# A change to a kernel

A Trainium2 kernel in raw Bass. Each change is traced through the code before it is run; then its result is given, and at the end why.

## The inputs

From the reference program:

~~~python
kernel_name = 'mk_decoder_preln_d1_seqx_r8_863f4c'
~~~

The reference program's inputs, by name, type and shape:

~~~text
x: float32 [64, 64, 128]
ctx_1024: float32 [64, 64, 128]
L0_attn_W_in: float32 [256, 128]
L0_attn_b_in: float32 [256]
L0_attn_W_s: float32 [128, 128]
L0_attn_b_s: float32 [128]
L0_attn_W_o: float32 [128, 128]
L0_attn_b_o: float32 [128]
L0_ffn_router_w: float32 [7, 128]
L0_ffn_routing_bias: float32 [7]
L0_ffn_sw1: float32 [352, 128]
L0_ffn_sw2: float32 [128, 352]
L0_ffn_sw3: float32 [352, 128]
L0_ffn_ew1: float32 [7, 352, 128]
L0_ffn_ew2: float32 [7, 128, 352]
L0_ffn_ew3: float32 [7, 352, 128]
~~~

## The kernel

This version passes the check below. Parts that the changes do not touch are left out, as marked.

~~~python
from contextlib import ExitStack
import numpy as np
import concourse.bass as bass
from concourse import mybir
F32 = mybir.dt.float32
F32R = mybir.dt.float32r
BF16 = mybir.dt.bfloat16
I32 = mybir.dt.int32
U32 = mybir.dt.uint32
ALU = mybir.AluOpType
ACT = mybir.ActivationFunctionType
AX_X = mybir.AxisListType.X
P = 128
NSEQ, T, D = 64, 64, 128
TOK = NSEQ * T
NT = TOK // P
CT = 4
NC = NT // CT
CW = CT * P
NE = 7
SH = NE
HID = 352
KC = 3
KW = [128, 128, HID - 256]
NS = (TOK - NE) // P + NE
NB4 = (NS + 2) // 4
ROW = D + 2
EPS = 1e-5
BIG = 1e30
class Track:
    def __init__(self, sem):
        self.sem, self.n = sem, 0
    def __call__(self, ins, by=1):
        self.n += by
        ins.then_inc(self.sem, by)
        return (self.sem, self.n)
def after(eng, *marks):
    for m in marks:
        if m is not None:
            eng.wait_ge(m[0], m[1])
def program(nc, x, ctx, ctxT, w_inT, b_in, w_sT, b_s, w_oT, b_o, router, r_bias, w13, w2, out):
    pe, dve, act, pool, sp = nc.tensor, nc.vector, nc.scalar, nc.gpsimd, nc.sync
    stack = ExitStack()
    with stack:
        def sem(name):
            return stack.enter_context(nc.semaphore(name))
        def sb(name, shape, dt=F32, at=stack):
            return at.enter_context(nc.sbuf_tensor(name, shape, dt))
        pe_done, dve_done, act_done, pool_done = (Track(sem(n)) for n in ("pe_done", "dve_done", "act_done", "pool_done"))
        bank = [stack.enter_context(nc.psum_tensor(f"bank{i}", [P, 512], F32)) for i in range(8)]
        def load(eng, dst, src, name):
            s = sem(name)
            eng.dma_start(dst, src).then_inc(s, 16)
            return (s, 16)
        def rows(ap):
            return ap.rearrange("b t d -> (b t) d").rearrange("(n p) d -> p n d", p=P)
        dist = nc.dram_tensor("dist", [NSEQ, T, T], F32, kind="Internal").ap()
        x3 = nc.dram_tensor("x3", [TOK, D], F32, kind="Internal").ap()
        routed = nc.dram_tensor("routed", [NS * P, ROW], F32, kind="Internal").ap()
        xr = sb("xr", [P, NT, D])
        w13_hi = sb("w13_hi", [P, NE + 1, 2 * HID], F32R)
        w13_lo = sb("w13_lo", [P, NE + 1, 2 * HID], F32R)
        w2_2 = sb("w2_2", [P, NE + 1, KC, 2, D], F32R)
        rt_2 = sb("rt_2", [P, 2, NE + 1], F32R)
# ... lines 65 to 70 left out
        BNR = 4
# ... lines 72 to 78 left out
        def fetch_table(func):
            act_done(act.activation(scratch[:, :], ident[0:1, 0:1], func))
            after(act, (act_done.sem, act_done.n))
# ... lines 82 to 90 left out
        rb = sb("rb", [P, NE])
# ... lines 92 to 99 left out
        w_sh = sb("w_sh", [P, NT])
        pos_i = sb("pos_i", [P, NT], I32)
        up_at = sb("up_at", [1, NB4 * 4 + 4], I32)
        down_at = sb("down_at", [1, NB4 * 4], I32)
# ... lines 104 to 118 left out
        def normalise(k, n, dst):
            return dve_done(dve.tensor_scalar(dst, xr[:, n, :], mvs[:, k, n, 0:1], rstds[:, k, n:n + 1], ALU.subtract, ALU.mult))
        with ExitStack() as st:
# ... lines 122 to 152 left out
            for c in range(NC):
                s = slice(c * CT, (c + 1) * CT)
                if c:
                    x_in.append(load(sp, xr[:, s, :], rows(x)[:, s, :], f"x_in{c}"))
                cn_in.append(load(sp, cn[:, s, :], rows(ctx)[:, s, :], f"cn_in{c}"))
                cT_in.append(load(sp, cT[:, c * CW:(c + 1) * CW], ctxT[:, c * CW:(c + 1) * CW], f"cT_in{c}"))
            m = pool_done(pool.memset(sel[:, :, :], 0.0))
            after(pool, m)
# ... lines 161 to 166 left out
            X_T, GATE, VAL, SV, OUT, S_T, BB, AB = bank
            hist = {}
            def old(name, c):
                return hist.get((name, c))
            def mark(name, c, m):
                hist[(name, c)] = m
                return m
# ... lines 174 to 263 left out
            def split_bias():
                m = pool_done(pool.memset(one[:, :], 1.0))
                after(act, m, m_bo)
                act_done(act.copy(one_r[:, :], one[:, :]))
                m = act_done(act.copy(bo_hi[:, :], bo[:, :]))
                after(dve, m, m_ident)
                m = dve_done(dve.tensor_tensor(bo_lo[:, :], bo[:, :], bo_hi[:, :].bitcast(F32), ALU.subtract))
                after(dve, m)
                m = dve_done(dve.tensor_scalar(bo_lo[:, :], bo_lo[:, :], ident[0:2, 1:2], None, ALU.mult))
                after(dve, m)
                return dve_done(dve.scalar_tensor_tensor(bo_2[:, :], bo_hi[:, :].bitcast(F32), ident[0:2, 0:1], bo_lo[:, :], ALU.mult, ALU.add))
# ... lines 275 to 284 left out
        m_rb = load(act, rb[:, :], r_bias.rearrange("(a e) -> a e", a=1).broadcast_to([P, NE]), "l_rb")
# ... lines 286 to 299 left out
        pool_done(pool.affine_select(out=tri[:, :], in_=tri[:, :], compare_op=ALU.is_gt, fill=0.0,
                                     base=0, pattern=[[1, P]], channel_multiplier=-1))
# ... lines 302 to 304 left out
        m_tri = pool_done(pool.memset(fill[:, ROW - 1:ROW].bitcast(I32), 1 << 20))
        loan = sb("loan", [P, NT, D])
        SLOTS = 3
        raw = loan[:, :, :].rearrange("p n d -> p (n d)")[:, 0:SLOTS * (2 * HID + KC * D)].rearrange("p (s w) -> p s w", s=SLOTS)
        with ExitStack() as st:
            BR = 8
            NB = T // BR
            MR = 16
            Q = NSEQ
# ... lines 314 to 316 left out
            R = sb("R", [Q, T + 1, T + 1], at=st)
# ... lines 318 to 322 left out
            F = sb("F", [Q, T, T + 1], BF16, at=st)
            dF = sb("dF", [Q, T, T], BF16, at=st)
            junk = sb("junk", [Q, T], BF16, at=st)
            W = sb("W", [Q, T + 1], at=st)
            Wd = sb("Wd", [Q, 2, 2, T], at=st)
            rt_raw = sb("rt_raw", [P, NE + 1], at=st)
# ... lines 329 to 348 left out
            m_fill = load(act, routed.rearrange("(k p) r -> p k r", p=P), fill[:, None, :].to_broadcast([P, NS, ROW]), "fill_out")
            row_dd = [m_dd[next(k for k, r in enumerate(blocks) if r.start <= i < r.stop)] for i in range(T)]
            raw_in, m_high, m_split = {}, {}, {}
            def fetch(e):
                slot_e = raw[:, e % SLOTS, :]
                after(sp, m_split.get(e + SLOTS))
                raw_in[e] = (load(sp, slot_e[:, 0:2 * HID], w13[:, e, :], f"w13_in{e}"),
                             load(sp, slot_e[:, 2 * HID:], w2[:, e, :, :].rearrange("p k d -> p (k d)"), f"w2_in{e}"))
            def parts_of(e):
                slot_e = raw[:, e % SLOTS, :]
                return ((slot_e[:, 0:2 * HID], w13_hi[:, e, :], w13_lo[:, e, :]),
                        (slot_e[:, 2 * HID:].rearrange("p (k d) -> p k d", k=KC), w2_2[:, e, :, 0, :], w2_2[:, e, :, 1, :]))
            def high_parts(e):
                after(act, *raw_in[e])
                m_high[e] = [act_done(act.copy(hi, a)) for a, hi, lo in parts_of(e)]
            def low_parts(e):
                for k, (a, hi, lo) in enumerate(parts_of(e)):
                    after(pool, m_high[e][k])
                    m_split[e] = pool_done(pool.tensor_tensor(lo, a, hi.bitcast(F32), ALU.subtract))
            for e in range(NE, NE - SLOTS, -1):
                fetch(e)
# ... lines 370 to 372 left out
            def column_of(k):
                r = slice(k * BR, (k + 1) * BR)
                qb = q[:, k % 2, :, :]
                after(pool, m_scan[r.stop - 1], m_w[k - 2] if k >= 2 else m_pads)
                m = pool_done(pool.tensor_tensor(qb, R[:, r, 1:], R[:, r, 0:T], ALU.subtract))
                after(act, m)
                m_sign[k] = act_done(act.activation(qb, qb, ACT.Sign))
            def column_end(k):
                r = slice(k * BR, (k + 1) * BR)
                after(pool, m_sign[k], m_pads)
                m_w[k] = pool_done(pool.tensor_tensor(w[:, r, :], four_less_1[0:Q, None, :].to_broadcast([Q, BR, T]), q[:, k % 2, :, :], ALU.subtract))
            def choose(i):
                after(dve, m_left[i], m_w[i // BR])
                m_v[i] = dve_done(dve.scalar_tensor_tensor(v[:, i, 1:], left[:, i, 1:], 0.0, w[:, i, :], ALU.is_equal, ALU.mult))
            def spread(k):
                r = slice(k * BR, (k + 1) * BR)
                after(dve, m_v[r.stop - 1])
                flat = [a[:, r, :].rearrange("q i j -> q (i j)") for a in (F, left, v)]
                m_F[k] = dve_done(dve.tensor_tensor_scan(*flat, 0.0, ALU.mult, ALU.add))
            def steps(k):
                r = slice(k * BR, (k + 1) * BR)
                after(pool, m_F[k])
                m_dF[k] = pool_done(pool.tensor_tensor(dF[:, r, :], F[:, r, 1:], F[:, r, 0:T], ALU.subtract))
            LAG = 16
            after(dve, m_pads)
            for i in range(T + LAG):
# ... lines 399 to 410 left out
                if i < T and i % BR == BR - 1:
                    column_of(i // BR)
                    column_end(i // BR)
                    if i // BR < SLOTS:
                        high_parts(NE - i // BR)
                if i >= LAG and (i - LAG) % BR == BR - 1:
                    spread((i - LAG) // BR)
                    steps((i - LAG) // BR)
            l = load(sp, rt_raw[:, :], router, "rt_in")
            after(act, l)
            m = act_done(act.copy(rt_2[:, 0, :], rt_raw[:, :]))
            after(pool, m)
            m_rt = pool_done(pool.tensor_tensor(rt_2[:, 1, :], rt_raw[:, :], rt_2[:, 0, :].bitcast(F32), ALU.subtract))
            for e in range(NE, -1, -1):
                low_parts(e)
                if e - SLOTS >= 0:
                    fetch(e - SLOTS)
                    high_parts(e - SLOTS)
# ... lines 429 to 436 left out
            WT = bank[0]
# ... lines 438 to 446 left out
        xT_hi = sb("xT_hi", [P, TOK], F32R)
        xT_lo = sb("xT_lo", [P, TOK], F32R)
# ... lines 449 to 456 left out
        ALIGN, X_T, LOGIT = bank[1:3], bank[6:8], bank[0]
# ... lines 458 to 463 left out
        def aligned(c):
# ... lines 465 to 488 left out
            for t in range(CT):
                n = c * CT + t
                m_n = act_done(act.activation(pay[:, n, 0:D], xr[:, n, :], ACT.Identity, bias=shift[:, n:n + 1], scale=rstds[:, 2, n:n + 1]))
            after(pe, m_n, old("xT_lo", c - 2))
            for t in range(CT):
# ... lines 494 to 497 left out
            m_hi = mark("xT_hi", c, act_done(act.copy(xT_hi[:, a], X_T[b][:, :])))
            after(dve, m_hi)
            m_lo = mark("xT_lo", c, dve_done(dve.tensor_tensor(xT_lo[:, a], X_T[b][:, :], xT_hi[:, a].bitcast(F32), ALU.subtract)))
            after(pe, m_lo, m_hi, m_rt)
            for t in range(CT):
                n = c * CT + t
                r = slice(n * P, (n + 1) * P)
                o = LOGIT[:, n * 2 * (NE + 1):(n + 1) * 2 * (NE + 1)]
                pe.matmul(o, xT_hi[:, r], rt_2[:, :, :], start=True, stop=False, skip_group_check=True)
                m = pe_done(pe.matmul(o[:, 0:NE + 1], xT_lo[:, r], rt_2[:, 0, :], start=False, stop=True, skip_group_check=True))
            mark("logit", c, m)
        under_way, started = [], 0
        while under_way or started < NC:
# ... lines 511 to 516 left out
        slot = sb("slot", [P, 4, 2])
        number = sb("number", [P, 4, 1])
        h_hi = sb("h_hi", [P, 2, KC, CW], F32R)
        h_lo = sb("h_lo", [P, 2, KC, CW], F32R)
        xs_hi = sb("xs_hi", [P, 2, P], F32R)
        xs_lo = sb("xs_lo", [P, 2, P], F32R)
        class Region:
            def __init__(self, a):
                self.flat, self.at = a[:, :, :].rearrange("p n d -> p (n d)"), 0
            def take(self, *shape, parts=P):
                n = int(np.prod(shape))
                a = self.flat[0:parts, self.at:self.at + n]
                self.at += n
                assert self.at <= NT * D
                names = " ".join("abc"[:len(shape)])
                return a.rearrange(f"p ({names}) -> p {names}", **dict(zip(names.split(), shape))) if len(shape) > 1 else a
        context_rows, router_rows = Region(cn), Region(loan)
        g = context_rows.take(2, CW)
        h32 = context_rows.take(KC, CW)
        y = context_rows.take(4, D)
        base_rows = context_rows.take(4, D)
        stage3_end = [(tr.sem, tr.n) for tr in (pe_done, dve_done, act_done)]
        for e in (pe, dve, act):
            after(e, *stage3_end)
        A, U, Y, HT = bank[2:5:2], bank[3:6:2], bank[6:8], bank[0:2]
        free = {}
        def three(o, lhs, rhs):
            (lh, ll), (rh, rl) = lhs, rhs
            return [(o, lh, rh), (o, lh, rl), (o, ll, rh)]
        def products(ps):
            for k, (o, l, r) in enumerate(ps):
                ins = pe.matmul(o, l, r, start=(k == 0), stop=(k == len(ps) - 1))
            return ins
        def down(o, pieces):
            for k, (hh, hl, w) in enumerate(pieces):
                pe.matmul(o, hh, w, start=(k == 0), stop=False, skip_group_check=True)
                ins = pe.matmul(o[:, 0:D], hl, w[:, 0:D], start=False, stop=(k == KC - 1), skip_group_check=True)
            return ins
        def shared(c):
            b = c % 2
            a = slice(c * CW, (c + 1) * CW)
            xT = (xT_hi[:, a], xT_lo[:, a])
            def up(k):
                kw, i = KW[k], (c * KC + k) % 2
                after(pe, m_split[SH], free.get(("U", i)))
                wa = slice(k * P, k * P + kw)
                wu = slice(HID + k * P, HID + k * P + kw)
                m_a = pe_done(products(three(A[i][0:kw, :], (w13_hi[:, SH, wa], w13_lo[:, SH, wa]), xT)))
                m_u = pe_done(products(three(U[i][0:kw, :], (w13_hi[:, SH, wu], w13_lo[:, SH, wu]), xT)))
                after(act, m_a, free.get(("g", i)))
                return m_u, act_done(act.activation(g[0:kw, i, :], A[i][0:kw, :], ACT.Silu))
            def multiply(k, m_u, m_g):
                kw, i = KW[k], (c * KC + k) % 2
                after(dve, m_g, m_u, free.get(("h32", k)))
                m = free[("U", i)] = free[("g", i)] = dve_done(dve.tensor_tensor(h32[0:kw, k, :], U[i][0:kw, :], g[0:kw, i, :], ALU.mult))
                after(act, m, free.get(("h", b)) if k == 0 else None)
                return act_done(act.copy(h_hi[0:kw, b, k, :], h32[0:kw, k, :]))
            def low_part(k, m_hi):
                kw, i = KW[k], (c * KC + k) % 2
                after(dve, m_hi)
                free[("h32", k)] = dve_done(dve.tensor_tensor(h_lo[0:kw, b, k, :], h32[0:kw, k, :], h_hi[0:kw, b, k, :].bitcast(F32), ALU.subtract))
                return free[("h32", k)]
            m_up = [None] * KC
            m_up[0] = up(0)
            yield
            m_up[1] = up(1)
            hi = multiply(0, *m_up[0])
            yield
            m_up[2] = up(2)
            hi, before = multiply(1, *m_up[1]), hi
            low_part(0, before)
            yield
            hi, before = multiply(2, *m_up[2]), hi
            low_part(1, before)
            yield
            m_lo = low_part(2, hi)
            yield
            after(pe, m_lo, free.get("Y"))
            for t in range(CT):
                r = slice(t * P, (t + 1) * P)
                yb = Y[t // 2][:, (t % 2) * 2 * D:(t % 2 + 1) * 2 * D]
                m = pe_done(down(yb, [(h_hi[0:KW[k], b, k, r], h_lo[0:KW[k], b, k, r], w2_2[0:KW[k], SH, k, :, :].rearrange("p a d -> p (a d)"))
                                      for k in range(KC)]))
            free[("h", b)] = m
            yield
            assert "m_ws" in done
            after(dve, m, done["m_ws"])
            ms = []
            for part in range(2):
                for t in range(CT):
                    n = c * CT + t
                    if part:
                        after(dve, ms[t])
                    yb = Y[t // 2][:, (2 * (t % 2) + part) * D:(2 * (t % 2) + part + 1) * D]
                    m = dve_done(dve.scalar_tensor_tensor(xr[:, n, :], yb, w_sh[:, n:n + 1], xr[:, n, :], ALU.mult, ALU.add))
                    ms.append(m)
            free["Y"] = m
            mark("x3", c, m)
        x3_out = []
        def store_x3():
            while old("x3", len(x3_out)):
                c = len(x3_out)
                after(sp, old("x3", c))
                s = slice(c * CT, (c + 1) * CT)
                x3_out.append(load(sp, x3.rearrange("(n p) d -> p n d", p=P)[:, s, :], xr[:, s, :], f"x3_out{c}"))
        done = {}
        shared_run = {"next": 0, "rounds": 0, "under_way": []}
        def shared_round():
            r = shared_run
            if r["rounds"] % KC == 0 and r["next"] < NC:
                r["under_way"].append(shared(r["next"]))
                r["next"] += 1
            r["under_way"] = [gen for gen in r["under_way"][::-1] if next(gen, "end") != "end"][::-1]
            r["rounds"] += 1
            return r["under_way"] or r["next"] < NC
        lg, pr, oh, key, t1 = (router_rows.take(NT, NE) for _ in range(5))
        cnt, incl, base, lt = (router_rows.take(NE, NT) for _ in range(4))
# ... lines 634 to 636 left out
        ekf = router_rows.take(NS, parts=1)
        oh_b = sb("oh_b", [P, NT, NE], BF16)
        RANK, COUNT = bank[1], bank[1][:, 256:512]
        steps_done = [0]
        after(dve, old("logit", NC - 1), m_rb, m_split[0])
        lgp = LOGIT[:, :].rearrange("p (n a e) -> p n a e", a=2, e=NE + 1)[:, :, :, 0:NE]
        def chain(ins):
            m = dve_done(ins)
            steps_done[0] += 1
            if steps_done[0] in ROUNDS_AT:
                shared_round()
            after(dve, m)
            return m
        ROUNDS_AT = (6, 9, 12, 15, 18, 21, 24)
        def over_e(a):
            return a[:, :, None].to_broadcast([P, NT, NE])
        chain(dve.tensor_tensor(lg[:, :, :], lgp[:, :, 0, :], rb[:, None, :].to_broadcast([P, NT, NE]), ALU.add))
        chain(dve.tensor_tensor(lg[:, :, :], lgp[:, :, 1, :], lg[:, :, :], ALU.add))
        m = chain(dve.tensor_scalar(lg[:, :, :], lg[:, :, :], -50.0, 50.0, ALU.max, ALU.min))
        after(act, m)
        m = act_done(act.activation(pr[:, :, :], lg[:, :, :], ACT.Sigmoid))
# ... lines 658 to 689 left out
        m_pos = chain(dve.tensor_copy(pos_i[:, :], pos[:, :]))
        chain(dve.tensor_tensor(ekc[:, :, :], ends[0:1, None, 0:NE - 1].to_broadcast([1, NS, NE - 1]),
                                iota_f[0:1, 0:NS, None].to_broadcast([1, NS, NE - 1]), ALU.is_le))
        chain(dve.tensor_reduce(ekf[:, :], ekc[:, :, :], AX_X, ALU.add))
        chain(dve.tensor_scalar(up_at[:, 0:NS], ekf[:, :], float(2 * HID), None, ALU.mult))
        m_ek = chain(dve.tensor_scalar(down_at[:, 2:NS + 2], ekf[:, :], float(KC * 2 * D), None, ALU.mult))
        s_put = sem("s_put")
        after(pool, m_pos, m_fill, m_id)
        for n in range(NT):
            pool.indirect_dma_start(routed, bass.IndirectOffsetOnAxis(ap=pos_i[:, n:n + 1], axis=0), pay[:, n, :], None,
                                    bounds_check=NS * P - 1).then_inc(s_put, 16)
        m_put = (s_put, NT * 16)
        store_x3()
        after(sp, m_put)
        m_meta = load(sp, meta[:, :, :], routed.rearrange("(k p) r -> p k r", p=P)[:, :, D:], "meta_in")
        s_x, s_xh, s_xl, s_a, s_u, s_g, s_h, s_t, s_hh, s_hl, s_y, s_ys, s_rn, s_y1 = (sem("tile_" + n) for n in
            ("x", "x_hi", "x_lo", "a", "u", "silu", "h", "hT", "hT_hi", "hT_lo", "y", "y_out", "row_no", "y_part"))
        s_xi = [sem("tile_in0"), sem("tile_in1")]
        s_o = [sem(f"tile_put{k}") for k in range(4)]
        s_b = [sem(f"tile_base{k}") for k in range(4)]
        X = [hb[:, CW - P:] for hb in HT]
        out_rows = out.rearrange("b t d -> (b t) d")
        def cols(start, n):
            return slice(start, start + n) if isinstance(start, int) else bass.ds(start, n)
        meta_flat = meta[:, :, :].rearrange("p k r -> p (k r)")
        def x_load(k, i, again):
            if again:
                sp.wait_ge(s_x, k - 1)
            sp.dma_start(xs[:, i, :], routed[cols(k * P, P), 0:D]).then_inc(s_xi[i], 16)
        def x_turn(k, i, pair):
            pe.wait_ge(s_xi[i], (pair + 1) * 16)
            pe.transpose(X[1 - i], xs[:, i, :], ident[:, :]).then_inc(s_x, 1)
        w13_flat_hi = w13_hi[:, :, :].rearrange("p e h -> p (e h)")
        w13_flat_lo = w13_lo[:, :, :].rearrange("p e h -> p (e h)")
        w2_flat = w2_2[:, :, :, :, :].rearrange("p e k a d -> p (e k a d)")
        def x_high(k, i):
            act.wait_ge(s_x, k + 1)
            act.copy(xs_hi[:, i, :], X[1 - i]).then_inc(s_xh, 1)
        def x_low(k, i):
            dve.wait_ge(s_xh, k + 1)
            dve.tensor_tensor(xs_lo[:, i, :], X[1 - i], xs_hi[:, i, :].bitcast(F32), ALU.subtract).then_inc(s_xl, 1)
        def routed_step(s, j4, pair, do, blk=None):
            i = j4 % 2
            j = 1 - i
            if "up" in do:
                base = expert_at(up_reg[j4], 2 * HID)
                pe.wait_ge(s_xl, s + 1)
                if "up again" in do:
                    pe.wait_ge(s_h, s - 1)
                xT = (xs_hi[:, i, :], xs_lo[:, i, :])
                for o, off, sg in ((A[i], 0, s_a), (U[i], HID, s_u)):
                    hi = w13_flat_hi[:, bass.ds(base + off, HID)]
                    lo = w13_flat_lo[:, bass.ds(base + off, HID)]
                    products(three(o[:, 0:HID], xT, (hi, lo))).then_inc(sg, 1)
            if j4 == 0:
                pe.load(down_reg, down_at[0:1, cols(s, 4)])
            if j4 == 3:
                pe.load(up_reg, up_at[0:1, cols(s + 1, 4)])
            if "turn" in do:
                if "turn again" in do:
                    pe.wait_ge(s_hl, s - 2)
            if "x" in do:
                x_turn(s + 2, i, pair + 1)
            if "turn" in do:
                pe.wait_ge(s_h, s)
                for k in range(KC):
                    ins = pe.transpose(HT[j][0:KW[k], k * P:(k + 1) * P], g[:, j, k * P:k * P + KW[k]], ident[:, :])
                ins.then_inc(s_t, 1)
            if "down" in do:
                base = expert_at(down_reg[j4], KC * 2 * D)
                pe.wait_ge(s_hl, s - 1)
                if "down again" in do:
                    pe.wait_ge(s_ys, s - 3)
                down(Y[i][:, 0:2 * D], [(h_hi[0:KW[k], i, k, 0:P], h_lo[0:KW[k], i, k, 0:P], w2_flat[0:KW[k], bass.ds(base + k * 2 * D, 2 * D)])
                                        for k in range(KC)]).then_inc(s_y, 1)
            if "up" in do:
                act.wait_ge(s_a, s + 1)
                if "up again" in do:
                    act.wait_ge(s_t, s - 1)
                act.activation(g[:, i, 0:HID], A[i][:, 0:HID], ACT.Silu).then_inc(s_g, 1)
                dve.wait_ge(s_u, s + 1)
                dve.wait_ge(s_g, s + 1)
                dve.tensor_tensor(g[:, i, 0:HID], U[i][:, 0:HID], g[:, i, 0:HID], ALU.mult).then_inc(s_h, 1)
            if "turn" in do:
                act.wait_ge(s_t, s)
            if "x" in do:
                x_high(s + 2, i)
                if "turn" not in do:
                    x_low(s + 2, i)
            if "turn" in do:
                if "turn again" in do:
                    act.wait_ge(s_y, s - 2)
                act.copy(h_hi[:, j, 0:2, 0:P], HT[j][:, 0:2 * P].rearrange("p (k t) -> p k t", k=2)).then_inc(s_hh, 1)
                act.copy(h_hi[0:KW[2], j, 2, 0:P], HT[j][0:KW[2], 2 * P:3 * P]).then_inc(s_hh, 1)
                dve.wait_ge(s_hh, s * 2)
                if "x" in do:
                    x_low(s + 2, i)
                dve.tensor_tensor(h_lo[:, j, 0:2, 0:P], HT[j][:, 0:2 * P].rearrange("p (k t) -> p k t", k=2),
                                  h_hi[:, j, 0:2, 0:P].bitcast(F32), ALU.subtract)
                dve.tensor_tensor(h_lo[0:KW[2], j, 2, 0:P], HT[j][0:KW[2], 2 * P:3 * P],
                                  h_hi[0:KW[2], j, 2, 0:P].bitcast(F32), ALU.subtract).then_inc(s_hl, 1)
            if "down" in do:
                dve.wait_ge(s_rn, s - 1)
                dve.wait_ge(s_y, s - 1)
                k4 = (j4 - 2) % 4
                weight = slot[:, k4, 0:1]
                turns = (s - 2) // 4 + 1 if isinstance(s, int) else blk if j4 < 2 else blk + 1
                dve.wait_ge(s_b[k4], turns * 16)
                if "put again" in do:
                    dve.wait_ge(s_o[k4], turns * 16 - 16)
                dve.scalar_tensor_tensor(y[:, k4, :], Y[i][:, 0:D], weight, base_rows[:, k4, :], ALU.mult, ALU.add).then_inc(s_y1, 1)
                dve.tensor_copy(number[:, k4, :], meta_flat[:, cols((s - 2) * 2 + 1, 1)])
            if "up" in do:
                dve.tensor_copy(slot[:, j4, :], meta_flat[:, cols(s * 2, 2)]).then_inc(s_rn, 1)
                if isinstance(s, int):
                    pool.wait_ge(s_rn, s + 1)
                else:
                    pool.wait_ge(s_rn, slot_due)
                    pool.reg_add(slot_due, slot_due, 1)
                pool.indirect_dma_start(base_rows[:, j4, :], None, x3, bass.IndirectOffsetOnAxis(ap=slot[:, j4, 1:2].bitcast(U32), axis=0),
                                        bounds_check=TOK - 1, oob_is_err=False).then_inc(s_b[j4], 16)
            if "down" in do:
                dve.wait_ge(s_y1, s - 1)
                dve.scalar_tensor_tensor(y[:, k4, :], Y[i][:, D:2 * D], weight, y[:, k4, :], ALU.mult, ALU.add).then_inc(s_ys, 1)
                if isinstance(s, int):
                    pool.wait_ge(s_ys, s - 1)
                else:
                    pool.wait_ge(s_ys, y_due)
                    pool.reg_add(y_due, y_due, 1)
                pool.indirect_dma_start(out_rows, bass.IndirectOffsetOnAxis(ap=number[:, k4, :].bitcast(U32), axis=0),
                                        y[:, k4, :], None, bounds_check=TOK - 1, oob_is_err=False).then_inc(s_o[k4], 16)
            if "load" in do:
                x_load(s + 4, i, True)
# ... lines 823 to 828 left out
        after(pe, m_ek, m_pos)
        for k in range(2):
            x_turn(k, k, 0)
            x_high(k, k)
            x_low(k, k)
            x_load(k + 2, k, True)
        while shared_round():
            pass
# ... lines 837 to 839 left out
        slot_due = pool.alloc_register("slot_due")
        y_due = pool.alloc_register("y_due")
        up_reg = [pe.alloc_register(f"up_expert{k}") for k in range(4)]
        down_reg = [pe.alloc_register(f"down_expert{k}") for k in range(4)]
        def expert_at(reg, step):
            return pe.snap(reg, min_val=0, max_val=(NE - 1) * step)
        def parts(s):
            has = {"up": s < NS, "up again": 2 <= s, "turn": 1 <= s <= NS, "turn again": 3 <= s, "down": 2 <= s,
                   "down again": 4 <= s, "put again": 6 <= s, "x": s + 2 < NS, "load": s + 4 < NS}
            return {k for k, yes in has.items() if yes}
        pe.load(up_reg, up_at[0:1, 0:4])
        last_use = {0: [free[(n, i)] for n in ("U", "g") for i in range(2)],
                    1: [free[("h", i)] for i in range(2)],
                    2: [free["Y"]]}
        FIRST = 2
# ... lines 855 to 858 left out
        END = (NS - 4) // 4
# ... lines 860 to 867 left out
_OUTS = [((64, 64, 128), "float32")]
def kernel(**inputs):
# ... lines 870 to 876 left out
    w2 = _np.concatenate([g["ffn_ew2"], g["ffn_sw2"][None]])
    w13 = _np.concatenate([w1, w3], axis=1).transpose(2, 0, 1)
# ... lines 879 to 881 left out
    rt = _np.zeros((D, NE + 1), g["ffn_router_w"].dtype)
# ... lines 883 to 891 left out
    for name, a in args_np.items():
        a = _np.ascontiguousarray(a)
        arrays[f"in_{name}"] = a
        args.append(nc.dram_tensor(f"in_{name}", a.shape, _mybir.dt.from_np(a.dtype), kind="ExternalInput").ap())
    args.append(nc.dram_tensor("out_0", (64, 64, 128), _mybir.dt.float32, kind="ExternalOutput").ap())
# ... lines 897 to 900 left out
~~~

## The check

Each version is built for the chip and then run in the instruction-level simulator with its race detector on. The run must end, and the outputs must be finite and agree with the reference within bounds. A version can fail by a data race, a semaphore race, a deadlock, NaN or inf, wrong values, a read of memory that it has not written, or a refusal by the build. The simulator fills memory that was never written with NaN and refuses most reads of bytes that still belong to an earlier tile. The race detector takes semaphore waits and drains, with what follows from them, as order. Queue order serves between TensorE's matmuls and transposes, except in the row-tile case below; on another engine it does not order a compute instruction's write after an earlier compute instruction's read, whatever the distance. It also counts as data races, when nothing orders them, two engines on one PSUM bank and 32-partition quadrant, reads included; two matmuls from different row tiles of one tiling mode into one bank and quadrant; and two Pool instructions in which different Q7 cores both read or both write the same 16 partitions, the cores being counted from each operand's start partition. A wait on an engine's compute instruction covers its earlier compute instructions. Most reads of SBUF or PSUM bytes last written under another tensor's name are refused, padding included.

## Change 1, to the kernel above

~~~diff
--- before.py
+++ after.py
@@ -58,10 +58,9 @@
         x3 = nc.dram_tensor("x3", [TOK, D], F32, kind="Internal").ap()
         routed = nc.dram_tensor("routed", [NS * P, ROW], F32, kind="Internal").ap()
         xr = sb("xr", [P, NT, D])
-        w13_hi = sb("w13_hi", [P, NE + 1, 2 * HID], F32R)
-        w13_lo = sb("w13_lo", [P, NE + 1, 2 * HID], F32R)
-        w2_2 = sb("w2_2", [P, NE + 1, KC, 2, D], F32R)
-        rt_2 = sb("rt_2", [P, 2, NE + 1], F32R)
+        w13_sb = sb("w13_sb", [P, NE + 1, 2 * HID])
+        w2_sb = sb("w2_sb", [P, NE + 1, KC, D])
+        rt = sb("rt", [P, NE + 1])
         ident = sb("ident", [P, P])
         iota_i = sb("iota_i", [P, P], I32)
         iota_f = sb("iota_f", [P, P])
@@ -156,6 +155,9 @@
                     x_in.append(load(sp, xr[:, s, :], rows(x)[:, s, :], f"x_in{c}"))
                 cn_in.append(load(sp, cn[:, s, :], rows(ctx)[:, s, :], f"cn_in{c}"))
                 cT_in.append(load(sp, cT[:, c * CW:(c + 1) * CW], ctxT[:, c * CW:(c + 1) * CW], f"cT_in{c}"))
+            m_rt = load(sp, rt[:, :], router, "rt_in")
+            m_w13 = {e: load(sp, w13_sb[:, e, :], w13[:, e, :], f"w13_in{e}") for e in range(NE, -1, -1)}
+            m_w2 = {e: load(sp, w2_sb[:, e, :, :], w2[:, e, :, :], f"w2_in{e}") for e in range(NE, -1, -1)}
             m = pool_done(pool.memset(sel[:, :, :], 0.0))
             after(pool, m)
             m_sel = pool_done(pool.affine_select(out=sel[:, :, :], in_=sel[:, :, :], compare_op=ALU.not_equal, fill=1.0,
@@ -304,8 +306,6 @@
         after(pool, m3)
         m_tri = pool_done(pool.memset(fill[:, ROW - 1:ROW].bitcast(I32), 1 << 20))
         loan = sb("loan", [P, NT, D])
-        SLOTS = 3
-        raw = loan[:, :, :].rearrange("p n d -> p (n d)")[:, 0:SLOTS * (2 * HID + KC * D)].rearrange("p (s w) -> p s w", s=SLOTS)
         with ExitStack() as st:
             BR = 8
             NB = T // BR
@@ -325,7 +325,6 @@
             junk = sb("junk", [Q, T], BF16, at=st)
             W = sb("W", [Q, T + 1], at=st)
             Wd = sb("Wd", [Q, 2, 2, T], at=st)
-            rt_raw = sb("rt_raw", [P, NE + 1], at=st)
             fetch_table(ACT.Sqrt)
             after(sp, *m_dist, *stage1_end)
             blocks = [slice(0, 4), slice(4, 16), slice(16, 40), slice(40, 64)]
@@ -348,25 +347,6 @@
             after(act, m_tri)
             m_fill = load(act, routed.rearrange("(k p) r -> p k r", p=P), fill[:, None, :].to_broadcast([P, NS, ROW]), "fill_out")
             row_dd = [m_dd[next(k for k, r in enumerate(blocks) if r.start <= i < r.stop)] for i in range(T)]
-            raw_in, m_high, m_split = {}, {}, {}
-            def fetch(e):
-                slot_e = raw[:, e % SLOTS, :]
-                after(sp, m_split.get(e + SLOTS))
-                raw_in[e] = (load(sp, slot_e[:, 0:2 * HID], w13[:, e, :], f"w13_in{e}"),
-                             load(sp, slot_e[:, 2 * HID:], w2[:, e, :, :].rearrange("p k d -> p (k d)"), f"w2_in{e}"))
-            def parts_of(e):
-                slot_e = raw[:, e % SLOTS, :]
-                return ((slot_e[:, 0:2 * HID], w13_hi[:, e, :], w13_lo[:, e, :]),
-                        (slot_e[:, 2 * HID:].rearrange("p (k d) -> p k d", k=KC), w2_2[:, e, :, 0, :], w2_2[:, e, :, 1, :]))
-            def high_parts(e):
-                after(act, *raw_in[e])
-                m_high[e] = [act_done(act.copy(hi, a)) for a, hi, lo in parts_of(e)]
-            def low_parts(e):
-                for k, (a, hi, lo) in enumerate(parts_of(e)):
-                    after(pool, m_high[e][k])
-                    m_split[e] = pool_done(pool.tensor_tensor(lo, a, hi.bitcast(F32), ALU.subtract))
-            for e in range(NE, NE - SLOTS, -1):
-                fetch(e)
             m_scan, m_min, m_left = [None] * T, [None] * T, [None] * T
             m_sign = [None] * NB
             m_w, m_F, m_dF, m_v = [None] * NB, [None] * NB, [None] * NB, [None] * T
@@ -411,21 +391,9 @@
                 if i < T and i % BR == BR - 1:
                     column_of(i // BR)
                     column_end(i // BR)
-                    if i // BR < SLOTS:
-                        high_parts(NE - i // BR)
                 if i >= LAG and (i - LAG) % BR == BR - 1:
                     spread((i - LAG) // BR)
                     steps((i - LAG) // BR)
-            l = load(sp, rt_raw[:, :], router, "rt_in")
-            after(act, l)
-            m = act_done(act.copy(rt_2[:, 0, :], rt_raw[:, :]))
-            after(pool, m)
-            m_rt = pool_done(pool.tensor_tensor(rt_2[:, 1, :], rt_raw[:, :], rt_2[:, 0, :].bitcast(F32), ALU.subtract))
-            for e in range(NE, -1, -1):
-                low_parts(e)
-                if e - SLOTS >= 0:
-                    fetch(e - SLOTS)
-                    high_parts(e - SLOTS)
             m = None
             for i in range(T - 1, 0, -1):
                 after(dve, m, m_dF[i // BR], m_iota, m_pads)
@@ -444,8 +412,7 @@
             m_bounds = dve_done(dve.tensor_scalar(bounds[T:P, :, :], wt[T:P, :, :, 1], 0.25, float(T), ALU.mult, ALU.add))
             stage2_end = [(t.sem, t.n) for t in (pe_done, dve_done, act_done, pool_done)]
         mk = sb("mk", [P, 2, CT, P])
-        xT_hi = sb("xT_hi", [P, TOK], F32R)
-        xT_lo = sb("xT_lo", [P, TOK], F32R)
+        xT = sb("xT", [P, TOK])
         pay = sb("pay", [P, NT, ROW])
         middle = sb("middle", [P, NT])
         reach = sb("reach", [P, NT])
@@ -489,22 +456,17 @@
             for t in range(CT):
                 n = c * CT + t
                 m_n = act_done(act.activation(pay[:, n, 0:D], xr[:, n, :], ACT.Identity, bias=shift[:, n:n + 1], scale=rstds[:, 2, n:n + 1]))
-            after(pe, m_n, old("xT_lo", c - 2))
+            after(pe, m_n, old("xT", c - 2))
             for t in range(CT):
                 m = pe_done(pe.transpose(X_T[b][:, t * P:(t + 1) * P], pay[:, c * CT + t, 0:D], ident[:, :]))
             yield
             a = slice(c * CW, (c + 1) * CW)
             after(act, m)
-            m_hi = mark("xT_hi", c, act_done(act.copy(xT_hi[:, a], X_T[b][:, :])))
-            after(dve, m_hi)
-            m_lo = mark("xT_lo", c, dve_done(dve.tensor_tensor(xT_lo[:, a], X_T[b][:, :], xT_hi[:, a].bitcast(F32), ALU.subtract)))
-            after(pe, m_lo, m_hi, m_rt)
+            m_xT = mark("xT", c, act_done(act.copy(xT[:, a], X_T[b][:, :])))
+            after(pe, m_xT, m_rt)
             for t in range(CT):
                 n = c * CT + t
-                r = slice(n * P, (n + 1) * P)
-                o = LOGIT[:, n * 2 * (NE + 1):(n + 1) * 2 * (NE + 1)]
-                pe.matmul(o, xT_hi[:, r], rt_2[:, :, :], start=True, stop=False, skip_group_check=True)
-                m = pe_done(pe.matmul(o[:, 0:NE + 1], xT_lo[:, r], rt_2[:, 0, :], start=False, stop=True, skip_group_check=True))
+                m = pe_done(pe.matmul(LOGIT[:, n * (NE + 1):(n + 1) * (NE + 1)], xT[:, n * P:(n + 1) * P], rt[:, :], start=True, stop=True))
             mark("logit", c, m)
         under_way, started = [], 0
         while under_way or started < NC:
@@ -516,10 +478,8 @@
         meta = sb("meta", [P, NS, 2])
         slot = sb("slot", [P, 4, 2])
         number = sb("number", [P, 4, 1])
-        h_hi = sb("h_hi", [P, 2, KC, CW], F32R)
-        h_lo = sb("h_lo", [P, 2, KC, CW], F32R)
-        xs_hi = sb("xs_hi", [P, 2, P], F32R)
-        xs_lo = sb("xs_lo", [P, 2, P], F32R)
+        h = sb("h_ffn", [P, 2, KC, CW])
+        xsT = sb("xsT", [P, 2, P])
         class Region:
             def __init__(self, a):
                 self.flat, self.at = a[:, :, :].rearrange("p n d -> p (n d)"), 0
@@ -532,7 +492,6 @@
                 return a.rearrange(f"p ({names}) -> p {names}", **dict(zip(names.split(), shape))) if len(shape) > 1 else a
         context_rows, router_rows = Region(cn), Region(loan)
         g = context_rows.take(2, CW)
-        h32 = context_rows.take(KC, CW)
         y = context_rows.take(4, D)
         base_rows = context_rows.take(4, D)
         stage3_end = [(tr.sem, tr.n) for tr in (pe_done, dve_done, act_done)]
@@ -540,77 +499,51 @@
             after(e, *stage3_end)
         A, U, Y, HT = bank[2:5:2], bank[3:6:2], bank[6:8], bank[0:2]
         free = {}
-        def three(o, lhs, rhs):
-            (lh, ll), (rh, rl) = lhs, rhs
-            return [(o, lh, rh), (o, lh, rl), (o, ll, rh)]
-        def products(ps):
-            for k, (o, l, r) in enumerate(ps):
-                ins = pe.matmul(o, l, r, start=(k == 0), stop=(k == len(ps) - 1))
-            return ins
         def down(o, pieces):
-            for k, (hh, hl, w) in enumerate(pieces):
-                pe.matmul(o, hh, w, start=(k == 0), stop=False, skip_group_check=True)
-                ins = pe.matmul(o[:, 0:D], hl, w[:, 0:D], start=False, stop=(k == KC - 1), skip_group_check=True)
+            for k, (hk, w) in enumerate(pieces):
+                ins = pe.matmul(o, hk, w, start=(k == 0), stop=(k == KC - 1), skip_group_check=True)
             return ins
         def shared(c):
             b = c % 2
-            a = slice(c * CW, (c + 1) * CW)
-            xT = (xT_hi[:, a], xT_lo[:, a])
+            xc = xT[:, c * CW:(c + 1) * CW]
+            yb = Y[b]
             def up(k):
                 kw, i = KW[k], (c * KC + k) % 2
-                after(pe, m_split[SH], free.get(("U", i)))
+                after(pe, m_w13[SH], free.get(("U", i)))
                 wa = slice(k * P, k * P + kw)
                 wu = slice(HID + k * P, HID + k * P + kw)
-                m_a = pe_done(products(three(A[i][0:kw, :], (w13_hi[:, SH, wa], w13_lo[:, SH, wa]), xT)))
-                m_u = pe_done(products(three(U[i][0:kw, :], (w13_hi[:, SH, wu], w13_lo[:, SH, wu]), xT)))
+                m_a = pe_done(pe.matmul(A[i][0:kw, :], w13_sb[:, SH, wa], xc, start=True, stop=True))
+                m_u = pe_done(pe.matmul(U[i][0:kw, :], w13_sb[:, SH, wu], xc, start=True, stop=True))
                 after(act, m_a, free.get(("g", i)))
                 return m_u, act_done(act.activation(g[0:kw, i, :], A[i][0:kw, :], ACT.Silu))
             def multiply(k, m_u, m_g):
                 kw, i = KW[k], (c * KC + k) % 2
-                after(dve, m_g, m_u, free.get(("h32", k)))
-                m = free[("U", i)] = free[("g", i)] = dve_done(dve.tensor_tensor(h32[0:kw, k, :], U[i][0:kw, :], g[0:kw, i, :], ALU.mult))
-                after(act, m, free.get(("h", b)) if k == 0 else None)
-                return act_done(act.copy(h_hi[0:kw, b, k, :], h32[0:kw, k, :]))
-            def low_part(k, m_hi):
-                kw, i = KW[k], (c * KC + k) % 2
-                after(dve, m_hi)
-                free[("h32", k)] = dve_done(dve.tensor_tensor(h_lo[0:kw, b, k, :], h32[0:kw, k, :], h_hi[0:kw, b, k, :].bitcast(F32), ALU.subtract))
-                return free[("h32", k)]
+                after(dve, m_g, m_u, free.get(("h", b)) if k == 0 else None)
+                m = free[("U", i)] = free[("g", i)] = dve_done(dve.tensor_tensor(h[0:kw, b, k, :], U[i][0:kw, :], g[0:kw, i, :], ALU.mult))
+                return m
             m_up = [None] * KC
             m_up[0] = up(0)
             yield
             m_up[1] = up(1)
-            hi = multiply(0, *m_up[0])
+            multiply(0, *m_up[0])
             yield
             m_up[2] = up(2)
-            hi, before = multiply(1, *m_up[1]), hi
-            low_part(0, before)
+            multiply(1, *m_up[1])
             yield
-            hi, before = multiply(2, *m_up[2]), hi
-            low_part(1, before)
+            m_h = multiply(2, *m_up[2])
             yield
-            m_lo = low_part(2, hi)
-            yield
-            after(pe, m_lo, free.get("Y"))
+            after(pe, m_h, m_w2[SH], free.get(("Y", b)))
             for t in range(CT):
                 r = slice(t * P, (t + 1) * P)
-                yb = Y[t // 2][:, (t % 2) * 2 * D:(t % 2 + 1) * 2 * D]
-                m = pe_done(down(yb, [(h_hi[0:KW[k], b, k, r], h_lo[0:KW[k], b, k, r], w2_2[0:KW[k], SH, k, :, :].rearrange("p a d -> p (a d)"))
-                                      for k in range(KC)]))
+                m = pe_done(down(yb[:, t * D:(t + 1) * D], [(h[0:KW[k], b, k, r], w2_sb[0:KW[k], SH, k, :]) for k in range(KC)]))
             free[("h", b)] = m
             yield
             assert "m_ws" in done
             after(dve, m, done["m_ws"])
-            ms = []
-            for part in range(2):
-                for t in range(CT):
-                    n = c * CT + t
-                    if part:
-                        after(dve, ms[t])
-                    yb = Y[t // 2][:, (2 * (t % 2) + part) * D:(2 * (t % 2) + part + 1) * D]
-                    m = dve_done(dve.scalar_tensor_tensor(xr[:, n, :], yb, w_sh[:, n:n + 1], xr[:, n, :], ALU.mult, ALU.add))
-                    ms.append(m)
-            free["Y"] = m
+            for t in range(CT):
+                n = c * CT + t
+                m = dve_done(dve.scalar_tensor_tensor(xr[:, n, :], yb[:, t * D:(t + 1) * D], w_sh[:, n:n + 1], xr[:, n, :], ALU.mult, ALU.add))
+            free[("Y", b)] = m
             mark("x3", c, m)
         x3_out = []
         def store_x3():
@@ -638,8 +571,8 @@
         oh_b = sb("oh_b", [P, NT, NE], BF16)
         RANK, COUNT = bank[1], bank[1][:, 256:512]
         steps_done = [0]
-        after(dve, old("logit", NC - 1), m_rb, m_split[0])
-        lgp = LOGIT[:, :].rearrange("p (n a e) -> p n a e", a=2, e=NE + 1)[:, :, :, 0:NE]
+        after(dve, old("logit", NC - 1), m_rb)
+        lgp = LOGIT[:, 0:NT * (NE + 1)].rearrange("p (n e) -> p n e", e=NE + 1)[:, :, 0:NE]
         def chain(ins):
             m = dve_done(ins)
             steps_done[0] += 1
@@ -647,11 +580,10 @@
                 shared_round()
             after(dve, m)
             return m
-        ROUNDS_AT = (6, 9, 12, 15, 18, 21, 24)
+        ROUNDS_AT = (5, 8, 11, 14, 17, 20, 23)
         def over_e(a):
             return a[:, :, None].to_broadcast([P, NT, NE])
-        chain(dve.tensor_tensor(lg[:, :, :], lgp[:, :, 0, :], rb[:, None, :].to_broadcast([P, NT, NE]), ALU.add))
-        chain(dve.tensor_tensor(lg[:, :, :], lgp[:, :, 1, :], lg[:, :, :], ALU.add))
+        chain(dve.tensor_tensor(lg[:, :, :], lgp, rb[:, None, :].to_broadcast([P, NT, NE]), ALU.add))
         m = chain(dve.tensor_scalar(lg[:, :, :], lg[:, :, :], -50.0, 50.0, ALU.max, ALU.min))
         after(act, m)
         m = act_done(act.activation(pr[:, :, :], lg[:, :, :], ACT.Sigmoid))
@@ -692,7 +624,7 @@
                                 iota_f[0:1, 0:NS, None].to_broadcast([1, NS, NE - 1]), ALU.is_le))
         chain(dve.tensor_reduce(ekf[:, :], ekc[:, :, :], AX_X, ALU.add))
         chain(dve.tensor_scalar(up_at[:, 0:NS], ekf[:, :], float(2 * HID), None, ALU.mult))
-        m_ek = chain(dve.tensor_scalar(down_at[:, 2:NS + 2], ekf[:, :], float(KC * 2 * D), None, ALU.mult))
+        m_ek = chain(dve.tensor_scalar(down_at[:, 2:NS + 2], ekf[:, :], float(KC * D), None, ALU.mult))
         s_put = sem("s_put")
         after(pool, m_pos, m_fill, m_id)
         for n in range(NT):
@@ -702,8 +634,8 @@
         store_x3()
         after(sp, m_put)
         m_meta = load(sp, meta[:, :, :], routed.rearrange("(k p) r -> p k r", p=P)[:, :, D:], "meta_in")
-        s_x, s_xh, s_xl, s_a, s_u, s_g, s_h, s_t, s_hh, s_hl, s_y, s_ys, s_rn, s_y1 = (sem("tile_" + n) for n in
-            ("x", "x_hi", "x_lo", "a", "u", "silu", "h", "hT", "hT_hi", "hT_lo", "y", "y_out", "row_no", "y_part"))
+        s_x, s_xT, s_a, s_u, s_g, s_h, s_t, s_hT, s_y, s_ys, s_rn = (sem("tile_" + n) for n in
+            ("x", "xT", "a", "u", "silu", "h", "turned", "hT", "y", "y_out", "row_no"))
         s_xi = [sem("tile_in0"), sem("tile_in1")]
         s_o = [sem(f"tile_put{k}") for k in range(4)]
         s_b = [sem(f"tile_base{k}") for k in range(4)]
@@ -719,35 +651,28 @@
         def x_turn(k, i, pair):
             pe.wait_ge(s_xi[i], (pair + 1) * 16)
             pe.transpose(X[1 - i], xs[:, i, :], ident[:, :]).then_inc(s_x, 1)
-        w13_flat_hi = w13_hi[:, :, :].rearrange("p e h -> p (e h)")
-        w13_flat_lo = w13_lo[:, :, :].rearrange("p e h -> p (e h)")
-        w2_flat = w2_2[:, :, :, :, :].rearrange("p e k a d -> p (e k a d)")
-        def x_high(k, i):
+        w13_flat = w13_sb[:, :, :].rearrange("p e h -> p (e h)")
+        w2_flat = w2_sb[:, :, :, :].rearrange("p e k d -> p (e k d)")
+        def x_copy(k, i):
             act.wait_ge(s_x, k + 1)
-            act.copy(xs_hi[:, i, :], X[1 - i]).then_inc(s_xh, 1)
-        def x_low(k, i):
-            dve.wait_ge(s_xh, k + 1)
-            dve.tensor_tensor(xs_lo[:, i, :], X[1 - i], xs_hi[:, i, :].bitcast(F32), ALU.subtract).then_inc(s_xl, 1)
+            act.copy(xsT[:, i, :], X[1 - i]).then_inc(s_xT, 1)
         def routed_step(s, j4, pair, do, blk=None):
             i = j4 % 2
             j = 1 - i
             if "up" in do:
                 base = expert_at(up_reg[j4], 2 * HID)
-                pe.wait_ge(s_xl, s + 1)
+                pe.wait_ge(s_xT, s + 1)
                 if "up again" in do:
                     pe.wait_ge(s_h, s - 1)
-                xT = (xs_hi[:, i, :], xs_lo[:, i, :])
-                for o, off, sg in ((A[i], 0, s_a), (U[i], HID, s_u)):
-                    hi = w13_flat_hi[:, bass.ds(base + off, HID)]
-                    lo = w13_flat_lo[:, bass.ds(base + off, HID)]
-                    products(three(o[:, 0:HID], xT, (hi, lo))).then_inc(sg, 1)
+                pe.matmul(A[i][:, 0:HID], xsT[:, i, :], w13_flat[:, bass.ds(base, HID)], start=True, stop=True).then_inc(s_a, 1)
+                pe.matmul(U[i][:, 0:HID], xsT[:, i, :], w13_flat[:, bass.ds(base + HID, HID)], start=True, stop=True).then_inc(s_u, 1)
             if j4 == 0:
                 pe.load(down_reg, down_at[0:1, cols(s, 4)])
             if j4 == 3:
                 pe.load(up_reg, up_at[0:1, cols(s + 1, 4)])
             if "turn" in do:
                 if "turn again" in do:
-                    pe.wait_ge(s_hl, s - 2)
+                    pe.wait_ge(s_hT, (s - 2) * 2)
             if "x" in do:
                 x_turn(s + 2, i, pair + 1)
             if "turn" in do:
@@ -756,12 +681,12 @@
                     ins = pe.transpose(HT[j][0:KW[k], k * P:(k + 1) * P], g[:, j, k * P:k * P + KW[k]], ident[:, :])
                 ins.then_inc(s_t, 1)
             if "down" in do:
-                base = expert_at(down_reg[j4], KC * 2 * D)
-                pe.wait_ge(s_hl, s - 1)
+                base = expert_at(down_reg[j4], KC * D)
+                pe.wait_ge(s_hT, (s - 1) * 2)
                 if "down again" in do:
                     pe.wait_ge(s_ys, s - 3)
-                down(Y[i][:, 0:2 * D], [(h_hi[0:KW[k], i, k, 0:P], h_lo[0:KW[k], i, k, 0:P], w2_flat[0:KW[k], bass.ds(base + k * 2 * D, 2 * D)])
-                                        for k in range(KC)]).then_inc(s_y, 1)
+                down(Y[i][:, 0:D], [(h[0:KW[k], i, k, 0:P], w2_flat[0:KW[k], bass.ds(base + k * D, D)])
+                                    for k in range(KC)]).then_inc(s_y, 1)
             if "up" in do:
                 act.wait_ge(s_a, s + 1)
                 if "up again" in do:
@@ -773,21 +698,23 @@
             if "turn" in do:
                 act.wait_ge(s_t, s)
             if "x" in do:
-                x_high(s + 2, i)
-                if "turn" not in do:
-                    x_low(s + 2, i)
+                x_copy(s + 2, i)
             if "turn" in do:
                 if "turn again" in do:
                     act.wait_ge(s_y, s - 2)
-                act.copy(h_hi[:, j, 0:2, 0:P], HT[j][:, 0:2 * P].rearrange("p (k t) -> p k t", k=2)).then_inc(s_hh, 1)
-                act.copy(h_hi[0:KW[2], j, 2, 0:P], HT[j][0:KW[2], 2 * P:3 * P]).then_inc(s_hh, 1)
-                dve.wait_ge(s_hh, s * 2)
-                if "x" in do:
-                    x_low(s + 2, i)
-                dve.tensor_tensor(h_lo[:, j, 0:2, 0:P], HT[j][:, 0:2 * P].rearrange("p (k t) -> p k t", k=2),
-                                  h_hi[:, j, 0:2, 0:P].bitcast(F32), ALU.subtract)
-                dve.tensor_tensor(h_lo[0:KW[2], j, 2, 0:P], HT[j][0:KW[2], 2 * P:3 * P],
-                                  h_hi[0:KW[2], j, 2, 0:P].bitcast(F32), ALU.subtract).then_inc(s_hl, 1)
+                act.copy(h[:, j, 0:2, 0:P], HT[j][:, 0:2 * P].rearrange("p (k t) -> p k t", k=2)).then_inc(s_hT, 1)
+                act.copy(h[0:KW[2], j, 2, 0:P], HT[j][0:KW[2], 2 * P:3 * P]).then_inc(s_hT, 1)
+            if "up" in do:
+                if "down again" in do:
+                    dve.wait_ge(s_ys, s - 3)
+                dve.tensor_copy(slot[:, j4, :], meta_flat[:, cols(s * 2, 2)]).then_inc(s_rn, 1)
+                if isinstance(s, int):
+                    pool.wait_ge(s_rn, s + 1)
+                else:
+                    pool.wait_ge(s_rn, slot_due)
+                    pool.reg_add(slot_due, slot_due, 1)
+                pool.indirect_dma_start(base_rows[:, j4, :], None, x3, bass.IndirectOffsetOnAxis(ap=slot[:, j4, 1:2].bitcast(U32), axis=0),
+                                        bounds_check=TOK - 1, oob_is_err=False).then_inc(s_b[j4], 16)
             if "down" in do:
                 dve.wait_ge(s_rn, s - 1)
                 dve.wait_ge(s_y, s - 1)
@@ -797,20 +724,8 @@
                 dve.wait_ge(s_b[k4], turns * 16)
                 if "put again" in do:
                     dve.wait_ge(s_o[k4], turns * 16 - 16)
-                dve.scalar_tensor_tensor(y[:, k4, :], Y[i][:, 0:D], weight, base_rows[:, k4, :], ALU.mult, ALU.add).then_inc(s_y1, 1)
                 dve.tensor_copy(number[:, k4, :], meta_flat[:, cols((s - 2) * 2 + 1, 1)])
-            if "up" in do:
-                dve.tensor_copy(slot[:, j4, :], meta_flat[:, cols(s * 2, 2)]).then_inc(s_rn, 1)
-                if isinstance(s, int):
-                    pool.wait_ge(s_rn, s + 1)
-                else:
-                    pool.wait_ge(s_rn, slot_due)
-                    pool.reg_add(slot_due, slot_due, 1)
-                pool.indirect_dma_start(base_rows[:, j4, :], None, x3, bass.IndirectOffsetOnAxis(ap=slot[:, j4, 1:2].bitcast(U32), axis=0),
-                                        bounds_check=TOK - 1, oob_is_err=False).then_inc(s_b[j4], 16)
-            if "down" in do:
-                dve.wait_ge(s_y1, s - 1)
-                dve.scalar_tensor_tensor(y[:, k4, :], Y[i][:, D:2 * D], weight, y[:, k4, :], ALU.mult, ALU.add).then_inc(s_ys, 1)
+                dve.scalar_tensor_tensor(y[:, k4, :], Y[i][:, 0:D], weight, base_rows[:, k4, :], ALU.mult, ALU.add).then_inc(s_ys, 1)
                 if isinstance(s, int):
                     pool.wait_ge(s_ys, s - 1)
                 else:
@@ -826,11 +741,10 @@
         store_x3()
         while shared_run["rounds"] < (NC - 1) * KC + 5:
             shared_round()
-        after(pe, m_ek, m_pos)
+        after(pe, m_ek, m_pos, *m_w13.values(), *m_w2.values())
         for k in range(2):
             x_turn(k, k, 0)
-            x_high(k, k)
-            x_low(k, k)
+            x_copy(k, k)
             x_load(k + 2, k, True)
         while shared_round():
             pass
@@ -850,7 +764,7 @@
         pe.load(up_reg, up_at[0:1, 0:4])
         last_use = {0: [free[(n, i)] for n in ("U", "g") for i in range(2)],
                     1: [free[("h", i)] for i in range(2)],
-                    2: [free["Y"]]}
+                    2: [free[("Y", b)] for b in range(2)]}
         FIRST = 2
         for s in range(FIRST * 4):
             after(pe, *last_use.get(s, []))
~~~

### Trace

1. The hunks in order.
   - Allocations: w13_hi/w13_lo/w2_2/rt_2 become w13_sb [P,8,704], w2_sb [P,8,3,128], rt [P,8], all F32.
   - Stage 1: sp loads rt, w13 and w2 with no earlier wait.
   - Stage 2: raw slots in loan, fetch, high_parts, low_parts and rt_raw are gone.
   - Stage 3: one xT, one act copy per chunk, and one matmul per tile into 8 columns of LOGIT (bank 0).
   - Then h and xsT replace the split pairs, and h32 leaves the cn region.
   - shared: one fp32 matmul per product, Y[b] per chunk, one fewer yield.
   - Router: m_split[0] wait dropped, one chain step fewer, ROUNDS_AT shifted.
   - down_at: scale KC*D.
   - Semaphores: s_xT and s_hT replace the high/low ones, s_y1 goes.
   - routed_step: slot copy and base gather move before the down output.
   - Prologue waits for all weights; last_use takes both Y keys.

2. Space. Weights fall from 45056+24576+64 to 22528+12288+32 bytes per partition. xT goes from 32768 to 16384, h from 24576 to 12288. Everything shrinks, so no limit is approached.

3. Are the weights written before they are read? PE `up` has `after(pe, m_w13[SH], ...)`; down has `m_w2[SH]`; routed work follows `after(pe, m_ek, m_pos, *m_w13.values(), *m_w2.values())`; logits wait for `m_rt`. Each load has its own semaphore and waits for the full 16. Chunk 2 of w2 is used only on rows 0:96. Each new read is matched by its load.

4. Stage 3 bank reuse. X_T[b] is overwritten at chunk c after `old("xT", c - 2)`. The only printed reader of X_T[b] there is now the act copy that this mark names. For c=0 and 1 the key is negative, so None; c=7 waits for chunk 5. The body of aligned is partly left out. Logits occupy 32*8 = 256 columns, and each matmul is a whole group, so clearing the bank's bits loses no data. lgp takes `LOGIT[:, 0:NT * (NE + 1)]` as [P,32,7], matching lg.

5. loan without the m_split[0] wait: could pool still be touching it? The removed subtracts were its printed pool users. The remaining printed use is router_rows; dve also waits for stage3_end.

6. The shared generator. Segments are up0; up1+mul0; up2+mul1; mul2; down; adds. Chunk 0 runs rounds 0 to 5, chunk 1 starts at round 3. U/g index (c*3+k)%2: chunk 1 up(0) uses i=1 and waits for chunk 0's mul1 (round 2). At round 4 up(1) uses i=0 and waits for mul2 (round 3). At round 5 up(2) waits for chunk 1's mul0. That dve multiply waited for m_g, so A is free too. h[b] is overwritten after `free.get(("h", b))` at k=0, the down of c-2. PE's m_h is a dve count covering mul0 and mul1.

7. Y banks: chunk c writes only bank 6+b, four groups of 128 columns one after another, each complete before the next. dve reads after the last PE mark; chunk c+2 waits for `free.get(("Y", b))`. A concurrent chunk c+1 is in the other bank.

8. The assert on m_ws. Chunk 0's adds are now at the sixth call; before they came at the seventh. The line that sets done["m_ws"] is among those left out. Nothing printed shows it later than that sixth call, so no failure can be drawn, but the margin is unseen.

9. Tail rounds. The loop stops at 26 rounds. Chunk 7 starts at 21, so its down (round 25) is issued and its adds run in `while shared_round()`. At round 26 under_way empties and the loop ends with chunk 7 marked. The store and base wait that follow are in lines left out.

10. routed_step, xsT. x_copy(s+2,i) overwrites what both up matmuls at s read. At s=0 act waits for s_x≥3, and x_turn(2) follows the U matmul on PE, whose matmuls complete in program order per the Trainium skill's TensorE page. At s≥1 act waits for s_t≥s, also later. PE's up at s waits for `s_xT, s + 1`: copies 0..s, right.

11. HT banks. Step s writes HT[1-i] for both x and turn. s=0 writes bank 1 after s_xT≥1 (copy 0 has read it). s=1 writes bank 0 after s_xT≥2. s=2 writes bank 1 after s_xT≥3. s=3 waits for s_hT≥2, the two copies of step 1. A middle step 10 waits for 16, step 8's second copy; x_copy precedes it on act. At s=NS there is no x, and the same wait holds. No PE/act overlap in one bank.

12. h and down. Two increments per turn, so after step s-1 s_hT is 2(s-1): `pe.wait_ge(s_hT, (s - 1) * 2)` is exact (s=2: 2; s=10: 18). Act overwrites h[j] after s_y≥s-2, the down at s-1. Y[i] waits for s_ys≥s-3, the read at s-2.

13. The moved slot copy: is slot[j4] still needed? Its weight is read at s-2, since k4=(s-4)%4=j4. The new `dve.wait_ge(s_ys, s - 3)` names that read: s=4 waits for 1, s=10 waits for 7. The gather that read slot's column 1 at s-4 was waited for by dve through s_b[k4] at s-2. Pool's new gather into base_rows[j4] waits for s_rn≥s+1, after that dve wait, so the base read at s-2 is ordered. dve waits only for its own earlier increment, so no cycle forms.

14. number and y. number is copied before the final op, and pool waits for `s_ys, s - 1`, which covers it. Reuse at s=6 has turns=2 and waits for s_o≥16, the put from step 2. With one output op, removing s_y1 leaves no in-place second read of y.

15. Addresses. Up maximum is 6*704+352+352=4928 within 5632. Down base is expert*384, matching down_at's `float(KC * D)`; the largest end is 6*384+384=2688 of 3072. The lookahead positions 2..NS+1 are unchanged. Moving widths 512, 352 and 128 fit one bank; dve ops take one PSUM input.

16. last_use. Y is first used at s=2 and now waits for both chunks' adds; h through PE before the s=1 transposes, which act's s_t wait inherits. cn's region takes 1024+512+512=2048 of 4096, disjoint pieces; stage3_end precedes its dve and act users.

17. Weighing. No fault follows from printed lines. The riskiest new access is the earlier overwrite of slot/base_rows, closed by `dve.wait_ge(s_ys, s - 3)`. The residual doubt is where m_ws is set and the omitted loop setup. The forecast is a pass.

Verdict before the run: it passes the check (chance of passing: 85 in 100).

### Result

The version passed the check. It also gave the right result on a Trainium2 chip.

## Why change 1 passed

A near version failed with a data race:

~~~text
RaceCondition: Single-core race (core 0)
WRITE(slot) without proper synchronization with prior op READ(slot) which is DVE instruction #807, but this WRITE is only synchronized with DVE instructions through #804.
Prior Instruction I-4069 : DVE TensorScalarPtr out=[dt.float32@cn_set+1024:[[4096, 128], [1, 128]]] in=[dt.float32@bank6_set:[[512, 128], [1, 128]], dt.float32@slot_set:[[8, 128], [1, 1]], dt.float32@cn_set+1536:[[4096, 128], [1, 128]]] op0=AluOpType.mult reverse0=False op1=AluOpType.add reverse1=False apply_transpose=False is_tensor_scalar_addr=False is_scalar_tensor_tensor=True is_tensor_tensor_scan=False negate_second_output=False  update:S[tile_y_out]++1
[cut]
~~~

From that version to this one:

~~~diff
--- before.py
+++ after.py
@@ -706,4 +706,6 @@
                 act.copy(h[0:KW[2], j, 2, 0:P], HT[j][0:KW[2], 2 * P:3 * P]).then_inc(s_hT, 1)
             if "up" in do:
+                if "down again" in do:
+                    dve.wait_ge(s_ys, s - 3)
                 dve.tensor_copy(slot[:, j4, :], meta_flat[:, cols(s * 2, 2)]).then_inc(s_rn, 1)
                 if isinstance(s, int):
~~~

The change is most exposed where it moves `dve.tensor_copy(slot[:, j4, :], ...)` ahead of the down output and drops `s_y1`. At step s this copy overwrites the weight that the output op of step s-2 read, since there k4 = (s-4)%4 = j4. Both are DVE instructions. By the check's stated rule, queue order there does not order a write after an earlier read, so a wait must. `dve.wait_ge(s_ys, s - 3)` is that wait: at s=4 it needs 1, the increment of step 2's output op.

The near version lacks only these two lines. Its message names READ(slot) by DVE #807, the op that reads bank6 and slot column 0 and updates `tile_y_out`. Its operands, y at 1024 and base_rows at 1536, give k4=0, likely step 2, so the write is likely the copy at s=4. Its ordering reached only #804, likely step 2's multiply, through `s_h`, the step-3 transposes, `s_t`, and the step-4 Silu's `s_g`.

In the kernel before the change, step 3's `dve.wait_ge(s_y1, s - 1)` waited for a DVE op issued after both step-2 outputs, so the later copy was covered. The near version's behaviour on a chip: not run.

The trace in hindsight. Step 13 decided it: it matched k4 at s-2 with j4 at s, and named `s_ys` ≥ 1 at s=4 and ≥ 7 at s=10 as the cover for the weight read. Steps 10 to 12 recount correctly, 16 and 18 at step 10 included. Step 8 left the place of done["m_ws"] open. Its count of calls holds (the sixth, against the seventh before), and the pass settles that the assert is met. Steps 4, 9 and 16 rested in part on left-out lines of aligned, the stores and the loop setup, and the pass shows no fault there under the check.

To carry over. When a semaphore is removed and a DVE write into a rotating slot moves earlier, find the last DVE read of that slot and require a wait whose count covers that read, or an explicit drain between the two; under this check DVE queue order does not order them.
